# A change to a kernel

A Trainium2 kernel in Tile. Each change is traced through the code before it is run; then its result is given, and at the end why.

## The inputs

From the reference program:

~~~python
kernel_name = 'mk_adj_preln_d2_adj_256_6af9d3'
~~~

The reference program's inputs, by name, type and shape:

~~~text
x: float32 [128, 128, 256]
adj: float32 [128, 128, 128]
L0_gnn_weight: float32 [256, 256]
L0_gnn_bias: float32 [256]
L1_gnn_fc_w: float32 [256, 2048]
L1_gnn_fc_b: float32 [2048]
L1_gnn_q_w: float32 [256, 1]
L1_gnn_q_b: float32 [1]
L1_gnn_k_w: float32 [256, 1]
L1_gnn_k_b: float32 [1]
L1_gnn_fp_w: float32 [2048, 256]
L1_gnn_fp_b: float32 [256]
~~~

## The kernel

This version passes the check below.

~~~python
from contextlib import ExitStack
import concourse.bass as bass
import concourse.tile as tile
from concourse import mybir
from concourse.bass import ts
from concourse.masks import make_identity
from concourse._compat import with_exitstack
FP = mybir.dt.float32
AF = mybir.ActivationFunctionType
ALU = mybir.AluOpType
AX = mybir.AxisListType
PSUM = bass.MemoryType.PSUM
P = 128
D = 256
NC = D // P
H = 8
HD = H * D
GB = 4
Q = 32
NB = P // Q
NEG = -1000000000.0
EPS = 1e-5
@with_exitstack
def gnn_then_gat_kernel(
    ctx: ExitStack,
    tc: tile.TileContext,
    x: bass.AP,
    adj: bass.AP,
    w0: bass.AP,
    b0: bass.AP,
    fc_w: bass.AP,
    fc_b: bass.AP,
    q_w: bass.AP,
    q_b: bass.AP,
    k_w: bass.AP,
    k_b: bass.AP,
    fp_w: bass.AP,
    fp_b: bass.AP,
    out: bass.AP,
):
    nc = tc.nc
    NG = x.shape[0] // GB
    const = ctx.enter_context(tc.tile_pool(name="const", bufs=1))
    io = ctx.enter_context(tc.tile_pool(name="io", bufs=2))
    ident = const.tile([P, P], FP, name="ident")
    make_identity(nc, ident)
    eps = const.tile([P, 1], FP, name="eps")
    nc.vector.memset(eps, EPS)
    gp = ctx.enter_context(tc.tile_pool(name="group", bufs=2))
    at = ctx.enter_context(tc.tile_pool(name="attention", bufs=2))
    small = ctx.enter_context(tc.tile_pool(name="small", bufs=3))
    ps_m = ctx.enter_context(tc.tile_pool(name="ps_m", bufs=6, space=PSUM))
    ps_o = ctx.enter_context(tc.tile_pool(name="ps_o", bufs=1, space=PSUM))
    def load(g):
        xg = io.tile([P, GB, D], FP, name="xg", tag="xg")
        nc.sync.dma_start(xg, x[ts(g, GB)].rearrange("b n d -> n b d"))
        ag = io.tile([P, GB, P], FP, name="ag", tag="ag")
        nc.sync.dma_start(ag, adj[ts(g, GB)].rearrange("b n m -> n b m"))
        return xg, ag
    def load_blocks(s):
        s["agB"] = pool["un"].tile([P, GB, NB, Q], FP, name="agB", tag="agB", bufs=1)
        for j in range(NB):
            nc.sync.dma_start(
                s["agB"][ts(j, Q)],
                adj[ts(s["g"], GB), :, ts(j, Q)].rearrange("b (i r) c -> r b i c", r=Q),
            )
    first = load(0)
    w0_sb = const.tile([P, NC, D], FP, name="w0_sb")
    nc.sync.dma_start(w0_sb, w0.rearrange("(c p) o -> p c o", p=P))
    b0_bc = const.tile([P, D], FP, name="b0_bc")
    nc.sync.dma_start(b0_bc, b0.partition_broadcast(P))
    fpb_j = const.tile([P, D], FP, name="fpb_j")
    wts = const.tile([P, 7, H, P], FP, name="wts")
    wt = [wts[:, m] for m in range(7)]
    wqk = const.tile([P, NC, Q], FP, name="wqk")
    wqk_p = const.tile([P, NC, Q], FP, name="wqk_p")
    nc.gpsimd.memset(wqk_p, 0.0)
    mq = const.tile([P, 1], FP, name="mq")
    mk = const.tile([P, 1], FP, name="mk")
    lb = const.tile([P, 1], FP, name="lb")
    rb = const.tile([P, 1], FP, name="rb")
    heads = const.tile([P, H], FP, name="heads")
    setup = ExitStack()
    sp = setup.enter_context(tc.tile_pool(name="setup", bufs=1))
    turning = ExitStack()
    tp_ = turning.enter_context(tc.tile_pool(name="turning", bufs=1, side="right"))
    NK = HD // P
    ROWS = NK + 2 * NC
    rows_in = sp.tile([ROWS, P], FP, name="rows_in")
    nc.sync.dma_start(rows_in[0:NK], fc_b.rearrange("(k p) -> k p", p=P))
    nc.sync.dma_start(rows_in[NK : NK + NC], q_w.rearrange("(c p) o -> c (p o)", p=P))
    nc.sync.dma_start(rows_in[NK + NC : ROWS], k_w.rearrange("(c p) o -> c (p o)", p=P))
    fcw = tp_.tile([P, NC, HD], FP, name="fcw")
    for c in range(NC):
        nc.sync.dma_start(fcw[:, c], fc_w[ts(c, P)])
    fpw = sp.tile([P, NK, D], FP, name="fpw")
    qkb = sp.tile([P, 2], FP, name="qkb")
    def more_loads():
        nc.sync.dma_start(fpw, fp_w.rearrange("(k p) o -> p k o", p=P))
        nc.sync.dma_start(qkb[:, 0:1], q_b.partition_broadcast(P))
        nc.sync.dma_start(qkb[:, 1:2], k_b.partition_broadcast(P))
        for c in range(NC):
            nc.sync.dma_start(
                fpb_j.rearrange("p (j c q) -> p c j q", c=NC, q=Q)[:, c],
                fp_b.rearrange("(c j q) -> c j q", j=NB, q=Q)[c].partition_broadcast(P),
            )
    fcwT = sp.tile([P, NK, D], FP, name="fcwT")
    cols = sp.tile([P, ROWS], FP, name="cols")
    ones = sp.tile([P, P], FP, name="ones")
    nc.gpsimd.memset(ones, 1.0)
    fcb_qk = sp.tile([P, NC, NB, Q], FP, name="fcb_qk")
    nc.gpsimd.memset(fcb_qk, 0.0)
    def setup_rows():
        cp = ps_m.tile([P, ROWS], FP, name="cp", tag="m")
        nc.tensor.transpose(cp, rows_in, ident[0:ROWS, 0:ROWS])
        nc.vector.tensor_copy(cols, cp)
        for two in range(2):
            for c in range(NC):
                nc.gpsimd.tensor_tensor(
                    fcb_qk[:, c, :, two * H : two * H + H],
                    cols[:, 0:NK].rearrange("p (h c) -> p c h", c=NC)[:, c]
                    .unsqueeze(1)
                    .to_broadcast([P, NB, H]),
                    cols[:, NK + two * NC + c : NK + two * NC + c + 1]
                    .unsqueeze(2)
                    .to_broadcast([P, NB, H]),
                    ALU.mult,
                )
        rows = sp.tile([P, Q], FP, name="rows")
        nc.vector.tensor_reduce(
            rows, ident.rearrange("p (g r) -> p r g", r=Q), AX.X, ALU.add
        )
        nc.vector.tensor_reduce(mq, rows[:, 0:H], AX.X, ALU.add)
        nc.vector.tensor_reduce(mk, rows[:, H : 2 * H], AX.X, ALU.add)
        nc.vector.tensor_tensor(heads, rows[:, 0:H], rows[:, H : 2 * H], ALU.add)
    def setup_turn(c):
        for k4 in range(NK // 4):
            tp = ps_m.tile([P, 4, P], FP, name="tp", tag="m")
            for kk in range(4):
                nc.tensor.transpose(tp[:, kk, :], fcw[:, c, ts(4 * k4 + kk, P)], ident)
            copy = nc.vector.tensor_copy if k4 % 2 else nc.scalar.copy
            copy(
                fcwT[:, ts(k4, 4)].rearrange("p k (j c q) -> p k j c q", c=NC, q=Q)[:, :, :, c],
                tp.rearrange("p k (j q) -> p k j q", q=Q),
            )
    def setup_wqk(c):
        qk_cols = cols[:, NK:ROWS].rearrange("p (two c) -> p c two", two=2)
        wp = ps_m.tile([P, H, 2], FP, name="wp", tag="m")
        for h in range(H):
            for kk in range(NC):
                nc.tensor.matmul(
                    wp[:, h, :],
                    lhsT=fcwT[:, NC * h + kk, ts(c, P)],
                    rhs=qk_cols[:, kk, :],
                    start=(kk == 0),
                    stop=(kk == NC - 1),
                )
        nc.vector.tensor_copy(
            wqk_p[:, c, 0 : 2 * H].rearrange("p (two h) -> p two h", two=2),
            wp.rearrange("p h two -> p two h"),
        )
    def setup_wqk_order():
        for j in range(NB):
            for c in range(NC):
                n = 2 * (j % 2) + c
                nc.vector.tensor_copy(wqk[ts(j, Q), c], wqk_p[ts(n, Q), j // 2])
    def setup_weights(h, c, on_dve):
        to = (slice(0, 5, 4), slice(1, 3))
        mp = ps_m.tile([P, D], FP, name="mp", tag="m")
        for kk in range(NC):
            nc.tensor.matmul(
                mp,
                lhsT=fcwT[:, NC * h + kk, ts(c, P)],
                rhs=fpw[:, NC * h + kk, :],
                start=(kk == 0),
                stop=(kk == NC - 1),
            )
        copy = nc.vector.tensor_copy if on_dve else nc.scalar.copy
        copy(wts[:, to[c], h, :], mp.rearrange("p (o c) -> p o c", c=P))
    def setup_bias():
        bp = ps_m.tile([P, 1], FP, name="bp", tag="m")
        for kk in range(NC):
            nc.tensor.matmul(
                bp,
                lhsT=fcb_qk[:, kk].rearrange("p g r -> p (g r)"),
                rhs=ones[:, 0:1],
                start=(kk == 0),
                stop=(kk == NC - 1),
            )
        bias = sp.tile([P, 1], FP, name="bias")
        both = sp.tile([P, 1], FP, name="both")
        nc.vector.scalar_tensor_tensor(both, mq, qkb[:, 0:1], bp, ALU.mult, ALU.add)
        nc.vector.scalar_tensor_tensor(bias, mk, qkb[:, 1:2], both, ALU.mult, ALU.add)
        nc.vector.scalar_tensor_tensor(lb, bias, mq, mk, ALU.mult, ALU.add)
        nc.vector.scalar_tensor_tensor(rb, bias, mk, mq, ALU.mult, ALU.add)
    NV = NK - 4
    fb = sp.tile([P, D], FP, name="fb")
    fb2 = sp.tile([P, NK - NV, D], FP, name="fb2")
    def setup_fb(k):
        col = cols[:, k : k + 1]
        if k == 0:
            nc.vector.tensor_scalar(fb, fpw[:, k], col, None, ALU.mult)
        else:
            nc.vector.scalar_tensor_tensor(fb, fpw[:, k], col, fb, ALU.mult, ALU.add)
    def setup_fb2():
        n = NK - NV
        nc.gpsimd.tensor_tensor(
            fb2, fpw[:, NV:NK], cols[:, NV:NK].unsqueeze(2).to_broadcast([P, n, D]), ALU.mult
        )
        while n > 1:
            n //= 2
            nc.gpsimd.tensor_tensor(fb2[:, 0:n], fb2[:, 0:n], fb2[:, n : 2 * n], ALU.add)
    def setup_fpb():
        bp = ps_m.tile([P, D], FP, name="fb_ps", tag="m")
        nc.tensor.matmul(bp, lhsT=ones, rhs=fb, start=True, stop=False)
        nc.tensor.matmul(bp, lhsT=ones, rhs=fb2[:, 0], start=False, stop=True)
        nc.vector.tensor_tensor(
            fpb_j.rearrange("p (j c q) -> p c j q", c=NC, q=Q),
            bp.rearrange("p (c j q) -> p c j q", j=NB, q=Q),
            fpb_j.rearrange("p (j c q) -> p c j q", c=NC, q=Q),
            ALU.add,
        )
    def setup_sums(half):
        hs = ts(half, H // 2)
        nc.gpsimd.tensor_tensor(wt[6][:, hs], wt[2][:, hs], wt[4][:, hs], ALU.subtract)
        nc.vector.tensor_tensor(wt[4][:, hs], wt[4][:, hs], wt[0][:, hs], ALU.subtract)
        nc.vector.tensor_tensor(wt[5][:, hs], wt[2][:, hs], wt[4][:, hs], ALU.subtract)
        nc.gpsimd.tensor_tensor(wt[3][:, hs], wt[1][:, hs], wt[5][:, hs], ALU.subtract)
    def stats(s, key, src, b0):
        if b0 == 0:
            s[key] = small.tile([P, GB, 2], FP, name="mv", tag="mv")
        st = small.tile([P, 2, 6], FP, name="st", tag="st")
        for b in range(2):
            nc.vector.bn_stats(st[:, b, :], src[:, b0 + b, :])
            nc.vector.bn_aggr(s[key][:, b0 + b, :], st[:, b, :])
    def scale(s, key):
        rstd = small.tile([P, GB], FP, name="rstd", tag="rstd")
        nc.scalar.activation(rstd, s[key][:, :, 1], AF.Sqrt, bias=eps)
        nc.vector.reciprocal(rstd, rstd)
        nb = small.tile([P, GB], FP, name="nb", tag="nb")
        nc.vector.scalar_tensor_tensor(nb, s[key][:, :, 0], -1.0, rstd, ALU.mult, ALU.mult)
        s[key, "by"] = (rstd, nb)
    def apply(s, key, b, dst, src):
        rstd, nb = s[key, "by"]
        nc.scalar.activation(
            dst, src, AF.Relu, bias=nb[:, b : b + 1], scale=rstd[:, b : b + 1]
        )
    def begin(s):
        s["xg"], s["ag"] = load(s["g"]) if s["g"] else first
    def n1_stats(s, half):
        stats(s, "n1", s["xg"], 2 * half)
    def n1_scale(s):
        scale(s, "n1")
    def n1_apply(s, half):
        if half == 0:
            s["h"] = gp.tile([P, GB, D], FP, name="h", tag="h", bufs=1)
        for b in range(2 * half, 2 * half + 2):
            apply(s, "n1", b, s["h"][:, b], s["xg"][:, b])
    def add_b0(s):
        nc.gpsimd.tensor_tensor(
            s["xg"], s["xg"], b0_bc.unsqueeze(1).to_broadcast([P, GB, D]), ALU.add
        )
    def make_mask(s):
        s["mask"] = gp.tile([P, GB, P], FP, name="mask", tag="mask")
        nc.gpsimd.tensor_scalar(s["mask"], s["ag"], -1.0, -NEG, ALU.add, ALU.mult)
    def turn_blocks(s):
        s["adjT"] = gp.tile([P, GB, P], FP, name="adjT", tag="adjT", bufs=1)
        nc.vector.transpose(
            s["adjT"].rearrange("p b m -> p (b m)"), s["agB"].rearrange("p b i r -> p (b i r)")
        )
    def turn_adj(s):
        tp = ps_m.tile([P, GB, P], FP, name="adj_ps", tag="m")
        for b in range(GB):
            nc.tensor.transpose(tp[:, b, :], s["ag"][:, b, :], ident)
        s["adjT"] = gp.tile([P, GB, P], FP, name="adjT", tag="adjT", bufs=1)
        nc.scalar.copy(s["adjT"], tp)
    def first_a(s, b2):
        if b2 == 0:
            s["ahT"] = gp.tile([P, GB, NC, P], FP, name="ahT", tag="ahT", bufs=1)
        pp = ps_m.tile([P, 2, NC, P], FP, name="ah_ps", tag="m")
        for bb in range(2):
            b = 2 * b2 + bb
            for c in range(NC):
                nc.tensor.matmul(
                    pp[:, bb, c, :],
                    lhsT=s["h"][:, b, ts(c, P)],
                    rhs=s["adjT"][:, b, :],
                    start=True,
                    stop=True,
                )
        nc.scalar.copy(s["ahT"][:, ts(b2, 2)], pp)
    def first_b(s, b2):
        if b2 == 0:
            s["x1"] = gp.tile([P, GB, D], FP, name="x1", tag="x1", bufs=4)
        op = ps_m.tile([P, 2, D], FP, name="x1_ps", tag="m")
        for bb in range(2):
            for c in range(NC):
                nc.tensor.matmul(
                    op[:, bb, :],
                    lhsT=s["ahT"][:, 2 * b2 + bb, c, :],
                    rhs=w0_sb[:, c, :],
                    start=(c == 0),
                    stop=(c == NC - 1),
                )
        nc.vector.tensor_tensor(
            s["x1"][:, ts(b2, 2), :], op, s["xg"][:, ts(b2, 2), :], ALU.add
        )
    def n2_stats(s, half):
        stats(s, "n2", s["x1"], 2 * half)
    def n2_scale(s):
        scale(s, "n2")
    def n2_apply(s, half):
        if half == 0:
            s["h2"] = gp.tile([P, GB, NB, NC, Q], FP, name="h2", tag="h2", bufs=3)
        for b in range(2 * half, 2 * half + 2):
            apply(
                s, "n2", b, s["h2"][:, b],
                s["x1"][:, b].rearrange("p (c j q) -> p j c q", j=NB, q=Q),
            )
    def move_h2(s):
        s["hb"] = pool["un"].tile([P, NB, GB, NC, Q], FP, name="h2B", tag="h2B", bufs=1)
        for i in range(NB):
            for j in range(NB):
                nc.sync.dma_start(s["hb"][ts(j, Q), i], s["h2"][ts(i, Q), :, j])
    def turn_h2_blocks(s):
        s["h2T"] = gp.tile([P, GB, NC, P], FP, name="h2T", tag="h2T", bufs=1)
        nc.vector.transpose(
            s["h2T"].rearrange("p b c (i r) -> p i (b c) r", r=Q),
            s["hb"].rearrange("p i b c q -> p i (b c) q"),
        )
    def turn_h2(s, b2):
        if b2 == 0:
            s["h2T"] = gp.tile([P, GB, NC, P], FP, name="h2T", tag="h2T", bufs=1)
        tp = ps_m.tile([P, 2, NC, P], FP, name="h2T_ps", tag="m")
        for bb in range(2):
            for c in range(NC):
                nc.tensor.transpose(
                    tp[:, bb, c, :],
                    s["h2"][:, 2 * b2 + bb].rearrange("p j c q -> p (j c q)")[:, ts(c, P)],
                    ident,
                )
        nc.scalar.copy(s["h2T"][:, ts(b2, 2)], tp)
    def make_qk(s, w=wqk):
        qk = ps_m.tile([P, P], FP, name="qk_ps", tag="m")
        for b in range(GB):
            for c in range(NC):
                nc.tensor.matmul(
                    qk[ts(b, Q), :],
                    lhsT=w[:, c, :],
                    rhs=s["h2T"][:, b, c, :],
                    start=(c == 0),
                    stop=(c == NC - 1),
                )
        s["left"] = gp.tile([P, P], FP, name="left", tag="left")
        nc.vector.tensor_scalar(s["left"], qk, mq, lb, ALU.mult, ALU.add)
        kr = small.tile([P, P], FP, name="kr", tag="kr")
        nc.vector.tensor_scalar(kr, qk, mk, rb, ALU.mult, ALU.add)
        s["right"] = gp.tile([P, NB, H, Q], FP, name="right", tag="right", bufs=1)
        nc.gpsimd.tensor_tensor(
            s["right"],
            heads.unsqueeze(1).unsqueeze(3).to_broadcast([P, NB, H, Q]),
            kr.rearrange("p (j c) -> p j c", c=Q).unsqueeze(2).to_broadcast([P, NB, H, Q]),
            ALU.mult,
        )
    def logits(s, half, bs=range(GB)):
        js = ts(half, NB // 2)
        for b in bs:
            lp = ps_m.tile([P, NB // 2, H, Q], FP, name="logits", tag="m")
            s["l", half, b] = lp
            nc.tensor.matmul(
                lp,
                lhsT=s["left"][ts(b, Q), :],
                rhs=s["right"][ts(b, Q), js],
                start=True,
                stop=True,
            )
    def masked(s, half, bs=range(GB)):
        js = ts(half, NB // 2)
        for b in bs:
            if half == 0 and b % 2 == 0:
                s["a", b // 2] = at.tile([P, NB, 2, H, Q], FP, name="attn", tag="attn", bufs=3)
            nc.vector.tensor_tensor(
                s["a", b // 2][:, js, b % 2],
                s["l", half, b],
                s["mask"][:, b, :]
                .rearrange("p (j c) -> p j c", c=Q)[:, js]
                .unsqueeze(2)
                .to_broadcast([P, NB // 2, H, Q]),
                ALU.add,
            )
    def head_max(s, b):
        a = s["a", b // 2][:, :, b % 2]
        nc.vector.scalar_tensor_tensor(a, a, 0.01, a, ALU.mult, ALU.max)
        nmax = s["nmax", b] = small.tile([P, H], FP, name="nmax", tag="nmax", bufs=4)
        nc.vector.tensor_reduce(
            nmax, a.rearrange("p j h c -> p h j c"), AX.XY, ALU.max, negate=True
        )
        s["total", b] = small.tile([P, H], FP, name="total", tag="total", bufs=4)
    def exps(s, b, h0, nh):
        a = s["a", b // 2][:, :, b % 2]
        for h in range(h0, h0 + nh):
            nc.scalar.activation(
                a[:, :, h, :], a[:, :, h, :], AF.Exp,
                bias=s["nmax", b][:, h : h + 1], accum_out=s["total", b][:, h : h + 1],
            )
    def normal(s, b):
        a = s["a", b // 2][:, :, b % 2]
        total = s["total", b]
        nc.vector.reciprocal(total, total)
        nc.gpsimd.tensor_tensor(
            a, a, total.unsqueeze(1).unsqueeze(3).to_broadcast([P, NB, H, Q]), ALU.mult
        )
    def move(s, pair, queues=(nc.sync,)):
        ab = at.tile([P, NB, 2, H, Q], FP, name="attnB", tag="attnB")
        for i in range(NB):
            for j in range(NB):
                queues[(i + j) % len(queues)].dma_start(
                    ab[ts(j, Q), i], s["a", pair][ts(i, Q), j]
                )
        s["ab", pair] = ab
    def turn(s, b):
        aT = s["aT", b] = pool["attnT"].tile([P, H, P], FP, name="attnT", tag="attnT")
        nc.vector.transpose(
            aT.rearrange("p h (i r) -> p i h r", r=Q), s["ab", b // 2][:, :, b % 2]
        )
    HU = H // 2
    def aggregate(u, b, c):
        s, pair, half = u["s"], u["pair"], u["half"]
        u["g", b, c] = ps_m.tile([P, HU, P], FP, name="g_ps", tag="m")
        nc.tensor.matmul(
            u["g", b, c],
            lhsT=s["h2"][:, 2 * pair + b].rearrange("p j c q -> p (j c q)")[:, ts(c, P)],
            rhs=s["aT", 2 * pair + b][:, ts(half, HU), :],
            start=True,
            stop=True,
        )
    def take(u, b, c):
        g, f = u["g", b, c], u["f"]
        def new(m):
            f[m] = pool["un"].tile([P, HU, P], FP, name=f"f{m}", tag=f"f{m}")
            return f[m]
        if (b, c) == (0, 0):
            nc.scalar.copy(new(0), g)
        elif (b, c) == (1, 1):
            nc.scalar.copy(new(3), g)
        elif (b, c) == (1, 0):
            nc.vector.tensor_tensor(new(4), g, f[3], ALU.add)
            nc.vector.tensor_tensor(new(6), f[0], g, ALU.subtract)
            nc.gpsimd.tensor_tensor(new(5), f[4], f[0], ALU.subtract)
        else:
            nc.scalar.copy(new(1), g)
            nc.gpsimd.tensor_tensor(new(2), f[1], f[5], ALU.subtract)
    SLOT = [(0, 0), (0, 3), (1, 2), (0, 1), (0, 2), (1, 0), (1, 1)]
    ORDER = [("g", 0, 0), 3, 0, ("g", 1, 1), 1, 4, ("g", 1, 0), 6, 5, ("g", 0, 1), 2]
    FIRST = (3, 6)
    LAST = (4, 2)
    def multiply(u, m):
        half = u["half"]
        bank, slot = SLOT[m]
        if half == 0 and m in FIRST:
            u["s"]["acc", u["pair"], bank] = ps_o.tile(
                [P, 4, P], FP, name=f"acc{bank}", tag=f"acc{bank}"
            )
        acc = u["s"]["acc", u["pair"], bank]
        for h in range(HU):
            nc.tensor.matmul(
                acc[:, slot, :],
                lhsT=u["f"][m][:, h, :],
                rhs=wt[m][:, half * HU + h, :],
                start=(half == 0 and h == 0 and m in FIRST),
                stop=(half == 1 and h == HU - 1 and m in LAST),
            )
    def combine(u, m):
        s, pair = u["s"], u["pair"]
        z = s["z"][:, ts(pair, 2), :].rearrange("p b (h o) -> p (b h) o", o=P)
        def add(o, a, b):
            nc.vector.tensor_tensor(o, a, b, ALU.add)
        def both(t):
            return t.unsqueeze(1).to_broadcast([P, 2, P])
        acc = s["acc", pair, m == 2]
        if m == 4:
            p1 = small.tile([P, P], FP, name="p1", tag="p1", bufs=2)
            w = s["w"] = small.tile([P, 2, P], FP, name="w", tag="w", bufs=2)
            nc.vector.tensor_copy(p1, acc[:, 0])
            add(w, acc[:, 1:3], both(p1))
            add(z[:, 0], acc[:, 3], p1)
        elif m == 2:
            w = s["w"]
            p6 = small.tile([P, P], FP, name="p6", tag="p6", bufs=2)
            v = small.tile([P, 2, P], FP, name="v", tag="v", bufs=2)
            nc.vector.tensor_copy(p6, acc[:, 0])
            add(v, acc[:, 1:3], both(p6))
            add(z[:, 2:4], w, both(v[:, 0]))
            add(z[:, 1], w[:, 1], v[:, 1])
    def residual_a(s, pair):
        h = s["h2"][:, ts(pair, 2)].rearrange("p b j c q -> p b (j c q)")
        nc.gpsimd.tensor_tensor(h, h, fpb_j.unsqueeze(1).to_broadcast([P, 2, D]), ALU.add)
    def residual_b(s, pair):
        for b in range(2 * pair, 2 * pair + 2):
            z = s["z"][:, b].rearrange("p (c j q) -> p j c q", j=NB, q=Q)
            nc.gpsimd.tensor_tensor(z, z, s["h2"][:, b], ALU.add)
    def sigmoid(s, b0, nb):
        z = s["z"][:, b0 : b0 + nb]
        nc.scalar.activation(z, z, AF.Sigmoid)
    def finish(s, b0, nb):
        bs = slice(b0, b0 + nb)
        nc.gpsimd.tensor_tensor(s["z"][:, bs], s["z"][:, bs], s["x1"][:, bs], ALU.add)
        nc.sync.dma_start(
            out[GB * s["g"] + b0 : GB * s["g"] + b0 + nb].rearrange("b n d -> n b d"),
            s["z"][:, bs],
        )
    PLAN = [
        (0, "u", take, 0, 0, 0),
        (1, 1, logits, 0),
        (1, 1, masked, 0),
        (1, 2, add_b0),
        (3, "u", take, 0, 1, 1),
        (4, 1, logits, 1),
        (4, 1, masked, 1),
        (4, 2, make_mask),
        (6, 1, head_max, 0),
        (8, "u", take, 0, 1, 0),
        (9, "u", take, 0, 0, 1),
        (9, "u", combine, -1, 4),
        (9, 1, exps, 0, 0, 4),
        (10, 1, head_max, 1),
        (11, "u", take, 1, 0, 0),
        (11, "u", combine, -1, 2),
        (11, -1, residual_b, 1),
        (11, 1, exps, 0, 4, 4),
        (12, 1, normal, 0),
        (13, 2, first_a, 0),
        (13, 2, first_a, 1),
        (13, 1, exps, 1, 0, 1),
        (13, 1, head_max, 2),
        (14, "u", take, 1, 1, 1),
        (14, 1, exps, 1, 1, 3),
        (15, 1, exps, 1, 4, 4),
        (12, 0, turn, 2),
        (16, 0, turn, 3),
        (16, 2, first_b, 0),
        (17, 1, normal, 1),
        (17, "u", take, 1, 1, 0),
        (17, 1, exps, 2, 0, 4),
        (18, 2, first_b, 1),
        (18, 1, exps, 2, 4, 2),
        (18, 1, head_max, 3),
        (19, 2, n2_stats, 0),
        (20, "u", take, 1, 0, 1),
        (20, 1, exps, 2, 6, 2),
        (20, 1, move, 0),
        (21, 0, residual_a, 0),
        (21, 2, n2_stats, 1),
        (21, 1, exps, 3, 0, 2),
        (22, 1, normal, 2),
        (22, "u", take, 2, 0, 0),
        (23, 1, exps, 3, 2, 3),
        (24, 1, exps, 3, 5, 3),
        (25, "u", take, 2, 1, 1),
        (25, -1, sigmoid, 0, GB),
        (26, 2, n2_scale),
        (26, 3, n1_scale),
        (26, 1, normal, 3),
        (27, "u", combine, 1, 4),
        (27, 2, n2_apply, 0),
        (28, 2, n2_apply, 1),
        (28, 2, move_h2),
        (28, "u", take, 2, 1, 0),
        (29, 3, n1_apply, 0),
        (29, 1, turn, 0),
        (30, 4, begin),
        (30, 3, load_blocks),
        (38, 3, turn_blocks),
        (30, 1, move, 1),
        (31, "u", take, 2, 0, 1),
        (31, 1, turn, 1),
        (32, "u", combine, 1, 2),
        (32, 0, residual_b, 0),
        (33, "u", take, 3, 0, 0),
        (34, 3, n1_apply, 1),
        (34, -1, finish, 0, GB),
        (36, "u", take, 3, 1, 1),
        (40, 2, turn_h2_blocks),
        (41, 2, make_qk),
        (39, "u", take, 3, 1, 0),
        (39, 4, n1_stats, 0),
        (41, 4, n1_stats, 1),
        (42, "u", take, 3, 0, 1),
        (43, 0, residual_a, 1),
    ]
    groups = [{"g": g} for g in range(NG)]
    pool = {}
    ctx.enter_context(
        tc.manual_schedule(
            engines={
                mybir.EngineType.PE,
                mybir.EngineType.Activation,
                mybir.EngineType.DVE,
                mybir.EngineType.Pool,
                mybir.EngineType.SP,
            }
        )
    )
    s0, s1, s2, s3 = groups[:4]
    begin(s0)
    begin(s1)
    more_loads()
    for half in range(2):
        n1_stats(s0, half)
    n1_scale(s0)
    turn_adj(s0)
    for half in range(2):
        n1_apply(s0, half)
    setup_rows()
    first_a(s0, 0)
    first_a(s0, 1)
    add_b0(s0)
    make_mask(s0)
    first_b(s0, 0)
    first_b(s0, 1)
    setup_turn(0)
    for half in range(2):
        n2_stats(s0, half)
    n2_scale(s0)
    setup_turn(1)
    turning.close()
    pool["attnT"] = ctx.enter_context(tc.tile_pool(name="attnT", bufs=4, side="right"))
    n2_apply(s0, 0)
    n2_apply(s0, 1)
    for half in range(2):
        n1_stats(s1, half)
    n1_scale(s1)
    setup_bias()
    begin(s2)
    setup_fb2()
    for k in range(NV):
        setup_fb(k)
    setup_wqk(0)
    turn_h2(s0, 0)
    turn_h2(s0, 1)
    setup_wqk(1)
    make_qk(s0, wqk_p)
    for half in range(2):
        n1_apply(s1, half)
    turn_adj(s1)
    make_mask(s1)
    add_b0(s1)
    for half in range(2):
        n1_stats(s2, half)
    logits(s0, 0, (0, 1))
    logits(s0, 1, (0, 1))
    masked(s0, 0, (0, 1))
    masked(s0, 1, (0, 1))
    first_a(s1, 0)
    first_a(s1, 1)
    head_max(s0, 0)
    exps(s0, 0, 0, H)
    head_max(s0, 1)
    first_b(s1, 0)
    first_b(s1, 1)
    exps(s0, 1, 0, H)
    setup_weights(0, 0, True)
    normal(s0, 0)
    n2_stats(s1, 0)
    setup_weights(0, 1, True)
    n2_stats(s1, 1)
    setup_weights(1, 0, True)
    normal(s0, 1)
    setup_weights(1, 1, True)
    n2_scale(s1)
    n1_scale(s2)
    for half in range(2):
        n2_apply(s1, half)
    for h in range(2, 4):
        setup_weights(h, 0, True)
        setup_weights(h, 1, True)
    turn_h2(s1, 0)
    turn_h2(s1, 1)
    move(s0, 0, (nc.sync, nc.sync, nc.scalar))
    setup_weights(4, 0, True)
    setup_weights(4, 1, True)
    make_qk(s1, wqk_p)
    setup_wqk_order()
    logits(s0, 0, (2, 3))
    masked(s0, 0, (2, 3))
    logits(s0, 1, (2, 3))
    masked(s0, 1, (2, 3))
    for h in range(5, H):
        setup_weights(h, 0, False)
        setup_weights(h, 1, False)
    head_max(s0, 2)
    setup_sums(0)
    setup_fpb()
    exps(s0, 2, 0, H)
    turn(s0, 0)
    turn(s0, 1)
    setup.close()
    pool["un"] = ctx.enter_context(tc.tile_pool(name="unit", bufs=2))
    FIRST_PLAN = [
        (0, load_blocks, s2),
        (1, normal, s0, 2),
        (8, turn_blocks, s2),
        (1, head_max, s0, 3),
        (1, n1_apply, s2, 0),
        (1, n1_apply, s2, 1),
        (3, exps, s0, 3, 0, H),
        (5, begin, s3),
        (6, normal, s0, 3),
        (6, move, s0, 1),
        (7, setup_sums, 1),
        (18, turn, s0, 2),
        (18, turn, s0, 3),
        (21, n1_stats, s3, 0),
        (22, n1_stats, s3, 1),
    ]
    units = [None]
    for g in range(NG):
        cur = groups[g]
        cur["z"] = gp.tile([P, GB, D], FP, name="z", tag="z")
        last = units[-1]
        units = [{"s": cur, "pair": i // 2, "half": i % 2, "f": {}} for i in range(4)]
        for slot in range(4 * len(ORDER)):
            n, i = divmod(slot, len(ORDER))
            o = ORDER[i]
            if isinstance(o, tuple):
                aggregate(units[n], o[1], o[2])
            elif n or last:
                multiply(units[n - 1] if n else last, o)
            if g == 0:
                for at_, f, *args in FIRST_PLAN:
                    if at_ == slot:
                        f(*args)
            for at_, who, f, *args in PLAN:
                if at_ != slot or (g == 0 and f is turn and who == 0):
                    continue
                if who == "u":
                    u = last if args[0] < 0 else units[args[0]]
                    if u:
                        f(u, *args[1:])
                elif g + who in range(NG):
                    f(groups[g + who], *args)
            if g == NG - 1 and slot == 33:
                sigmoid(cur, 0, 2)
            if g == NG - 1 and slot == 35:
                finish(cur, 0, 2)
    for o in ORDER:
        if not isinstance(o, tuple):
            multiply(units[3], o)
            combine(units[3], o)
    residual_b(cur, 1)
    sigmoid(cur, 2, 2)
    finish(cur, 2, 2)
_INS = [
    "x", "adj", "L0_gnn_weight", "L0_gnn_bias", "L1_gnn_fc_w", "L1_gnn_fc_b", "L1_gnn_q_w",
    "L1_gnn_q_b", "L1_gnn_k_w", "L1_gnn_k_b", "L1_gnn_fp_w", "L1_gnn_fp_b",
]
_OUTS = [((128, 128, 256), "float32")]
def kernel(**inputs):
    import numpy as _np
    import concourse.bacc as _bacc
    import concourse.tile as _tile
    from concourse import mybir as _mybir
    from concourse.bass_utils import run_bass_kernel_spmd as _run
    nc = _bacc.Bacc("TRN2", target_bir_lowering=False, num_devices=1)
    arrays, args = {}, []
    for name in _INS:
        a = _np.ascontiguousarray(inputs[name])
        arrays[f"in_{name}_dram"] = a
        args.append(nc.dram_tensor(f"in_{name}_dram", a.shape, _mybir.dt.from_np(a.dtype), kind="ExternalInput").ap())
    for i, (shape, dtype) in enumerate(_OUTS):
        dt = _mybir.dt.from_np(_np.dtype(dtype))
        args.append(nc.dram_tensor(f"out_{i}_dram", shape, dt, kind="ExternalOutput").ap())
    with _tile.TileContext(nc) as tc:
        gnn_then_gat_kernel(tc, *args)
    r = _run(nc, [arrays], core_ids=[0])
    got = tuple(r.results[0][f"out_{i}_dram"] for i in range(len(_OUTS)))
    return got[0]
~~~

## The check

Each version is built for the chip and then run in the instruction-level simulator with its race detector on. The run must end, and the outputs must be finite and agree with the reference within bounds. A version can fail by a data race, a semaphore race, a deadlock, NaN or inf, wrong values, a read of memory that it has not written, or a refusal by the build. The simulator fills memory that was never written with NaN and refuses most reads of bytes that still belong to an earlier tile. Tile gives a tile its slot at its first write; tiles of one tag take their slots in the order in which the code first writes them, while other ready work may be reordered; a deadlock over slots is found when the kernel is built.

## Change 1, to the kernel above

~~~diff
--- before.py
+++ after.py
@@ -44,8 +44,8 @@
     io = ctx.enter_context(tc.tile_pool(name="io", bufs=2))
     ident = const.tile([P, P], FP, name="ident")
     make_identity(nc, ident)
-    eps = const.tile([P, 1], FP, name="eps")
-    nc.vector.memset(eps, EPS)
+    power = const.tile([P, 2, GB], FP, name="power")
+    nc.vector.memset(power, -0.5)
     gp = ctx.enter_context(tc.tile_pool(name="group", bufs=2))
     at = ctx.enter_context(tc.tile_pool(name="attention", bufs=2))
     small = ctx.enter_context(tc.tile_pool(name="small", bufs=3))
@@ -233,13 +233,18 @@
         for b in range(2):
             nc.vector.bn_stats(st[:, b, :], src[:, b0 + b, :])
             nc.vector.bn_aggr(s[key][:, b0 + b, :], st[:, b, :])
-    def scale(s, key):
-        rstd = small.tile([P, GB], FP, name="rstd", tag="rstd")
-        nc.scalar.activation(rstd, s[key][:, :, 1], AF.Sqrt, bias=eps)
-        nc.vector.reciprocal(rstd, rstd)
-        nb = small.tile([P, GB], FP, name="nb", tag="nb")
-        nc.vector.scalar_tensor_tensor(nb, s[key][:, :, 0], -1.0, rstd, ALU.mult, ALU.mult)
-        s[key, "by"] = (rstd, nb)
+    def scale(*norms):
+        n = len(norms)
+        rstd = small.tile([P, n, GB], FP, name="rstd", tag="rstd")
+        for i, (s, key) in enumerate(norms):
+            nc.vector.tensor_scalar(rstd[:, i], s[key][:, :, 1], EPS, None, ALU.add)
+        nc.gpsimd.tensor_tensor(rstd, rstd, power[:, 0:n], ALU.pow)
+        for i, (s, key) in enumerate(norms):
+            nb = small.tile([P, GB], FP, name="nb", tag="nb")
+            nc.vector.scalar_tensor_tensor(
+                nb, s[key][:, :, 0], -1.0, rstd[:, i], ALU.mult, ALU.mult
+            )
+            s[key, "by"] = (rstd[:, i], nb)
     def apply(s, key, b, dst, src):
         rstd, nb = s[key, "by"]
         nc.scalar.activation(
@@ -249,8 +254,6 @@
         s["xg"], s["ag"] = load(s["g"]) if s["g"] else first
     def n1_stats(s, half):
         stats(s, "n1", s["xg"], 2 * half)
-    def n1_scale(s):
-        scale(s, "n1")
     def n1_apply(s, half):
         if half == 0:
             s["h"] = gp.tile([P, GB, D], FP, name="h", tag="h", bufs=1)
@@ -307,8 +310,11 @@
         )
     def n2_stats(s, half):
         stats(s, "n2", s["x1"], 2 * half)
-    def n2_scale(s):
-        scale(s, "n2")
+    def scale_both(s):
+        norms = [(s, "n2")]
+        if s["g"] + 1 < NG:
+            norms.append((groups[s["g"] + 1], "n1"))
+        scale(*norms)
     def n2_apply(s, half):
         if half == 0:
             s["h2"] = gp.tile([P, GB, NB, NC, Q], FP, name="h2", tag="h2", bufs=3)
@@ -317,11 +323,15 @@
                 s, "n2", b, s["h2"][:, b],
                 s["x1"][:, b].rearrange("p (c j q) -> p j c q", j=NB, q=Q),
             )
-    def move_h2(s):
-        s["hb"] = pool["un"].tile([P, NB, GB, NC, Q], FP, name="h2B", tag="h2B", bufs=1)
+    def move_h2(s, part):
+        if part == 0:
+            s["hb"] = pool["un"].tile([P, NB, GB, NC, Q], FP, name="h2B", tag="h2B", bufs=1)
         for i in range(NB):
             for j in range(NB):
-                nc.sync.dma_start(s["hb"][ts(j, Q), i], s["h2"][ts(i, Q), :, j])
+                if part == (i % 2 and j > 1):
+                    (nc.scalar if i % 2 else nc.sync).dma_start(
+                        s["hb"][ts(j, Q), i], s["h2"][ts(i, Q), :, j]
+                    )
     def turn_h2_blocks(s):
         s["h2T"] = gp.tile([P, GB, NC, P], FP, name="h2T", tag="h2T", bufs=1)
         nc.vector.transpose(
@@ -511,12 +521,12 @@
         )
     PLAN = [
         (0, "u", take, 0, 0, 0),
-        (1, 1, logits, 0),
-        (1, 1, masked, 0),
+        (0, 1, logits, 0),
+        (0, 1, masked, 0),
         (1, 2, add_b0),
         (3, "u", take, 0, 1, 1),
-        (4, 1, logits, 1),
-        (4, 1, masked, 1),
+        (3, 1, logits, 1),
+        (3, 1, masked, 1),
         (4, 2, make_mask),
         (6, 1, head_max, 0),
         (8, "u", take, 0, 1, 0),
@@ -528,6 +538,7 @@
         (11, "u", combine, -1, 2),
         (11, -1, residual_b, 1),
         (11, 1, exps, 0, 4, 4),
+        (12, 0, turn, 2),
         (12, 1, normal, 0),
         (13, 2, first_a, 0),
         (13, 2, first_a, 1),
@@ -536,12 +547,12 @@
         (14, "u", take, 1, 1, 1),
         (14, 1, exps, 1, 1, 3),
         (15, 1, exps, 1, 4, 4),
-        (12, 0, turn, 2),
         (16, 0, turn, 3),
         (16, 2, first_b, 0),
         (17, 1, normal, 1),
         (17, "u", take, 1, 1, 0),
         (17, 1, exps, 2, 0, 4),
+        (18, 3, load_blocks),
         (18, 2, first_b, 1),
         (18, 1, exps, 2, 4, 2),
         (18, 1, head_max, 3),
@@ -551,37 +562,36 @@
         (20, 1, move, 0),
         (21, 0, residual_a, 0),
         (21, 2, n2_stats, 1),
+        (21, 2, scale_both),
         (21, 1, exps, 3, 0, 2),
         (22, 1, normal, 2),
         (22, "u", take, 2, 0, 0),
         (23, 1, exps, 3, 2, 3),
         (24, 1, exps, 3, 5, 3),
         (25, "u", take, 2, 1, 1),
-        (25, -1, sigmoid, 0, GB),
-        (26, 2, n2_scale),
-        (26, 3, n1_scale),
         (26, 1, normal, 3),
         (27, "u", combine, 1, 4),
         (27, 2, n2_apply, 0),
-        (28, 2, n2_apply, 1),
-        (28, 2, move_h2),
+        (27, 2, n2_apply, 1),
+        (28, 4, begin),
+        (28, 2, move_h2, 0),
         (28, "u", take, 2, 1, 0),
-        (29, 3, n1_apply, 0),
         (29, 1, turn, 0),
-        (30, 4, begin),
-        (30, 3, load_blocks),
-        (38, 3, turn_blocks),
         (30, 1, move, 1),
         (31, "u", take, 2, 0, 1),
+        (31, 2, move_h2, 1),
         (31, 1, turn, 1),
         (32, "u", combine, 1, 2),
         (32, 0, residual_b, 0),
         (33, "u", take, 3, 0, 0),
-        (34, 3, n1_apply, 1),
-        (34, -1, finish, 0, GB),
+        (33, -1, sigmoid, 0, GB),
+        (35, -1, finish, 0, GB),
         (36, "u", take, 3, 1, 1),
-        (40, 2, turn_h2_blocks),
-        (41, 2, make_qk),
+        (36, 2, turn_h2_blocks),
+        (37, 3, n1_apply, 0),
+        (38, 3, turn_blocks),
+        (38, 2, make_qk),
+        (39, 3, n1_apply, 1),
         (39, "u", take, 3, 1, 0),
         (39, 4, n1_stats, 0),
         (41, 4, n1_stats, 1),
@@ -607,7 +617,7 @@
     more_loads()
     for half in range(2):
         n1_stats(s0, half)
-    n1_scale(s0)
+    scale((s0, "n1"))
     turn_adj(s0)
     for half in range(2):
         n1_apply(s0, half)
@@ -621,7 +631,7 @@
     setup_turn(0)
     for half in range(2):
         n2_stats(s0, half)
-    n2_scale(s0)
+    scale((s0, "n2"))
     setup_turn(1)
     turning.close()
     pool["attnT"] = ctx.enter_context(tc.tile_pool(name="attnT", bufs=4, side="right"))
@@ -629,7 +639,7 @@
     n2_apply(s0, 1)
     for half in range(2):
         n1_stats(s1, half)
-    n1_scale(s1)
+    scale((s1, "n1"))
     setup_bias()
     begin(s2)
     setup_fb2()
@@ -667,8 +677,7 @@
     setup_weights(1, 0, True)
     normal(s0, 1)
     setup_weights(1, 1, True)
-    n2_scale(s1)
-    n1_scale(s2)
+    scale((s1, "n2"), (s2, "n1"))
     for half in range(2):
         n2_apply(s1, half)
     for h in range(2, 4):
~~~

### Trace

1. The hunks in order.
 - `eps` [P,1] is replaced by `power` [P,2,GB], memset to -0.5.
 - `scale(*norms)` replaces the Sqrt and reciprocal. Tag `rstd` is now up to [P,2,GB], with one `nb` per norm. Pool gets a `pow`.
 - `n1_scale` and `n2_scale` go; `scale_both(s)` takes ("n2" of s, "n1" of the next group).
 - `move_h2(s, part)` splits 16 DMAs into two parts on the sync and scalar queues; tag `h2B`.
 - PLAN: logits/masked at 0 and 3, `turn` 2 moved up the list, `load_blocks` at 18, `scale_both` at 21, n2_apply both at 27, `begin` at 28, move_h2 at 28 and 31, sigmoid at 33, finish at 35, turn_h2_blocks at 36, n1_apply at 37 and 39, make_qk at 38.
 - Prologue: calls become `scale((s0, "n1"))`, `scale((s0, "n2"))`, `scale((s1, "n1"))` and `scale((s1, "n2"), (s2, "n1"))`.
 - FIRST_PLAN has no hunk.

2. `power` is written once by `nc.vector.memset(power, -0.5)` before any `scale`. The read is `power[:, 0:n]` with n = 1 or 2, so shape [P,n,4] matches `rstd`. All operands of the Pool `pow` are fp32 in SBUF, and the rule against GpSimd touching PSUM is not met. The Trainium skill does not say whether `pow` is offered there; no printed line forbids it. `eps` has no remaining reader. The arithmetic (var + 1e-5)^-0.5 equals the old 1/sqrt(var + eps).

3. Are the `rstd` and `nb` rotations (bufs=3) deep enough? nb order: s0n1, s0n2, s1n1, s1n2, s2n1, then s2n2, s3n1 at g=0. The 4th reuses s0n1's slot and the 5th s0n2's, both applied by then. The 6th reuses s1n1's, applied before `turn_adj(s1)`. The 7th reuses s1n2's, applied in the prologue. s2n1 (the 5th) is applied at slot 1 of g=0. In steady state two are made at slot 21 and read at 27, 37 and 39, before the next slot 21. `rstd` needs fewer. Closed.

4. `move_h2` coverage: the test is `part == (i % 2 and j > 1)`. For i=0 and i=2 the right side is 0, so all four j go in part 0. For i=1 and i=3, j=0,1 give False, part 0; j=2,3 give True, part 1. That is 12 + 4 = 16, each once. Part 0 at 28 makes the tile, part 1 at 31 fills the rest, and `turn_h2_blocks` at 36 reads it. `h2` was written at 27. Scalar-issued DMAs are HWDGE and plain copies of one dtype, which is legal. The next h2B tile at slot 28 of the following group comes after that read. Closed.

5. `load_blocks` at 18 for g+3: `agB` has bufs=1. At g=0, s2's blocks load at slot 0 and are turned at slot 8; s3's load at 18 and are turned at 38. For g=1, s4 loads at 18, after s3's turn at g=0 slot 38. `adjT` bufs=1: s2's adjT is read by `first_a` at 13, and s3's is written at 38. For the next group `first_a` reads it at 13. `h` is written at 37 and 39, also after its last reader at 13. Closed.

6. `begin` at 28 for g+4: xg bufs=2 holds g+2 and g+3. The g+2 xg is last read by `first_b` at 16 and 18, and its ag by `make_mask` at 4. s3's xg was begun at FIRST_PLAN slot 5. It reuses s1's slot, whose last reader `first_b(s1, 1)` is in the prologue. Closed.

7. Moved sigmoid and finish: `z` has bufs=2. Group g-1's z is finished at slot 35 of g, and g+1's first write is at 27 of g+1. `residual_b` on -1 at 11 precedes the sigmoid at 33. `x1` bufs=4 covers g-1 to g+2, with g+3 first written at slot 16 of g+1. Closed.

8. logits at 0: `left`, `right` and `mask` of g+1 come from make_qk at 38 of the previous group, or from the prologue for s1. `turn_h2_blocks` at 36 precedes make_qk at 38 and waits on move_h2. The `turn` 2 entry only moves in the list; slot 12 still runs it at that slot. Closed.

9. Does `scale_both` have both statistics written before it reads? It reads `s[key][:, :, 1]`, all GB = 4 entries, in `nc.vector.tensor_scalar(rstd[:, i], s[key][:, :, 1], EPS, None, ALU.add)`.
 - The "n2" norm of g+2: `(19, 2, n2_stats, 0)` writes b=0,1, and `(21, 2, n2_stats, 1)` writes b=2,3, standing just above `(21, 2, scale_both)`. Complete.
 - The "n1" norm of g+3 for g=1: `n1_stats` on who=4 at 39 and 41 of g=0 gave group 4. Complete, likewise for the middle groups. Near the end, `if s["g"] + 1 < NG` drops the absent one (NG = 32; g=29 handles s31 with n2 only).
 - g=0: group 3's statistics do not come from PLAN, since who=4 at g=0 is group 4. They come from FIRST_PLAN: `(21, n1_stats, s3, 0)` and `(22, n1_stats, s3, 1)`.

10. Slot 21 of g=0 by hand. FIRST_PLAN is scanned first: `n1_stats(s3, 0)` makes mv [P,4,2] and writes rows b=0 and b=1. PLAN is scanned next: residual_a, n2_stats(s2, 1), `scale_both(s2)`. There norms = [(s2,"n2"), (s3,"n1")], as 2+1 < 32. The tensor_scalar for i=1 reads s3["n1"][:, 0:4, 1]. Rows 2 and 3 are written only by `n1_stats(s3, 1)` at slot 22, later in the code. The old kernel ran `n1_scale` at 26, after 22.

11. Can anything order slot 22's write before this read? Dependencies follow program order, so the later bn_aggr is a write after the read and must wait for it. Both are DVE instructions under `manual_schedule` listing DVE. Nothing else writes those rows.

12. What lies in those bytes? mv tiles of tag `mv`, bufs=3: s0n1, s0n2, s1n1, s2n1, s1n2, s2n2, s3n1. The 7th takes the slot of the 5th (s1n2), already read by `scale((s1, "n2"), (s2, "n1"))`, there ahead of the 4th (s2n1). So rows 2 and 3 still hold s1's "n2" statistics from an earlier tile, and the simulator refuses that read.

13. Weighing. The riskiest other items (Pool `pow`, the split move, the slot rotations) give no fault in the printed lines. The read of mv rows 2 and 3 at g=0, slot 21 is certain on every schedule. Were the read let through, s3's graphs b=2,3 would be normalised with s1's "n2" statistics and give wrong values, but the refused read comes first. The forecast is a read of bytes that the tile has not written and that belong to an earlier tile.

Verdict before the run: it reads memory that it has not written, or goes out of bounds (chance of passing: 3 in 100).

### Result

The version read memory that it had not written, or went out of bounds.

~~~text
RuntimeError: Attempt to read data for sbuf tensor mv_919 (id: 135) accessed memory that's potentially conflicting with
  - mv_480 (line 231, id: 76)
~~~

## Trying a fix

Step 10 found it: mv_919 is the s3 "n1" tile, and mv_480, made at line 231 by `stats`, is the earlier owner, the s1 "n2" tile. `scale_both` at slot 21 needs all rows; advancing FIRST_PLAN's second `n1_stats` to slot 21 supplies them and keeps the joint scale.

~~~diff
--- before.py
+++ after.py
@@ -721,5 +721,5 @@
         (18, turn, s0, 3),
         (21, n1_stats, s3, 0),
-        (22, n1_stats, s3, 1),
+        (21, n1_stats, s3, 1),
     ]
     units = [None]
~~~

FIRST_PLAN is scanned before PLAN, so at slot 21 all four rows of s3 are written before `scale_both` reads them. The x of s3 is loaded from slot 5, and no tile count or order of `mv` changes. Later groups have their statistics from slots 39 and 41 of the previous pass. What remains is a second fault in the reordered schedule, hidden until now; the recount of slots for `h2B`, `agB`, `attn` and `z` shows none. Chance of passing: 88 in 100.

The patched version passed the check.

The run confirms that all four rows of s3's statistics stand before `scale_both` reads them; the patched version was not run on a chip. This cures the fault by code order alone: the second half's writes now stand ahead of the read, and also ahead of `n2_stats(s2, 1)`, which the read does not need. It gives up only the one-slot stagger between s3's two halves, and no part of the change. Later groups take their rows from slots 39 and 41, so no other printed place needs mending.

## Why change 1 failed

In the simulator most reads may touch only bytes that their own tile has written; the rule comes from the check and the message. Before the change, `(26, 3, n1_scale)` stood after slot 22 and so protected the FIRST_PLAN lines. A chip would be harmed too (not run): by the code, the later write must wait for the read, so s3's graphs 2 and 3 would be normalised with stale mean and variance, likely s1's.

The trace in hindsight. Step 10 decided it, by scanning slot 21 by hand. Step 9 had isolated the pass g=0, where group 3 is fed from FIRST_PLAN, and step 12's count, seventh tile onto the fifth, recounts correctly and fits the message. Step 8 is false in one clause: of the three tiles `make_qk` writes only `left` and `right`, and the `mask` of g+1 comes from `make_mask` at slot 4 of the previous group (in the prologue for s1). It is still written well before slot 0, so the closure stands. Step 2 left open whether Pool accepts `pow`; the patched version keeps that line, so the build and simulator accept it, which settles nothing about the chip. The pass likewise supports the closures of the split `move_h2` and the slot rotations, in the simulator only.

To carry over. When a scheduled step is moved earlier or merged with another, check each group's producer slots, including those of the first pass when a separate warm-up list such as FIRST_PLAN supplies them, and check that every row the step reads is written by then.
